# A change to a kernel

A Trainium2 kernel in raw Bass. Each change is traced through the code before it is run; then its result is given, and at the end why.

## The inputs

From the reference program:

~~~python
kernel_name = 'mk_metaformer_d1_conv_nchw768_r4_2f63f2'
_drawn_inputs = setup_inputs
def setup_inputs(seed: int=0):
    np.random.seed(seed)
    _w = jnp.asarray
    def _rec_inputs():
        import jax
        import jax.numpy as jnp
        _gk = jax.random.key(seed)
        x = -0.0002221 + 1 * jax.random.normal(jax.random.fold_in(_gk, 1), (8, 192, 16, 16), jnp.float32)
        return x
    x = _rec_inputs()
    def _L0_conv_setup():
        import jax, jax.numpy as jnp
        import numpy as np
        K = 7
        PAD = K // 2
        EPS = 1e-12
        def _offsets():
            offs = []
            offs += [(i, i) for i in range(K)]
            offs += [(i, K // 2) for i in range(K)]
            offs += [(i, K - 1 - i) for i in range(K)]
            offs += [(K // 2, i) for i in range(K)]
            return offs
        key = jax.random.key(seed)
        k1, k2, k3 = jax.random.split(key, 3)
        B, C, H, W = (8, 192, 16, 16)
        OUT_C = 192
        feature = jax.random.normal(k1, (B, C, H, W), dtype=jnp.float32)
        conv_w = jax.random.normal(k2, (OUT_C, C + 4 * K), dtype=jnp.float32) * 0.02
        conv_b = jax.random.normal(k3, (OUT_C,), dtype=jnp.float32) * 0.02
        return {'feature': feature, 'conv_w': conv_w, 'conv_b': conv_b}
    _L0_conv_all = _L0_conv_setup()
    _L0_conv_in = {k: v for k, v in _L0_conv_all.items() if k in ('conv_w', 'conv_b')}
    del _L0_conv_all
    def _L0_ffn_setup():
        import jax, jax.numpy as jnp
        import numpy as np
        E = 8
        TOP_K = 2
        CAP_RATIO = 1.2
        key = jax.random.key(seed)
        k1, k2, k3, k4 = jax.random.split(key, 4)
        B, L, D, H = (2, 512, 192, 512)
        x = jax.random.normal(k1, (B, L, D), dtype=jnp.float32)
        Wg = jax.random.normal(k2, (D, E), dtype=jnp.float32) * 0.02
        W1 = jax.random.normal(k3, (E, D, 2 * H), dtype=jnp.float32) * 0.02
        W2 = jax.random.normal(k4, (E, H, D), dtype=jnp.float32) * 0.02
        return {'x': x, 'Wg': Wg, 'W1': W1, 'W2': W2}
    _L0_ffn_all = _L0_ffn_setup()
    _L0_ffn_in = {k: v for k, v in _L0_ffn_all.items() if k in ('Wg', 'W1', 'W2')}
    del _L0_ffn_all
    return {'x': x, 'L0_conv_conv_w': _L0_conv_in['conv_w'], 'L0_conv_conv_b': _L0_conv_in['conv_b'], 'L0_ffn_Wg': _L0_ffn_in['Wg'], 'L0_ffn_W1': _L0_ffn_in['W1'], 'L0_ffn_W2': _L0_ffn_in['W2']}
def setup_inputs(seed=0):
    import zlib
    import numpy as np
    out = dict(_drawn_inputs(seed))
    spreads = {}
    factors = {'L0_conv_conv_b': 2.894, 'L0_ffn_Wg': 5.361, 'L0_ffn_W1': 4.639, 'L0_ffn_W2': 4.642}
    for name, (base, spread) in spreads.items():
        noise = np.random.default_rng([zlib.crc32(name.encode()), seed]).standard_normal(out[name].shape)
        drawn = base * np.exp(spread * noise) if base else spread * noise
        out[name] = jnp.asarray(drawn.astype(out[name].dtype))
    for name, factor in factors.items():
        out[name] = (out[name] * factor).astype(out[name].dtype)
    return out
~~~

## The kernel

This version passes the check below. Parts that the changes do not touch are left out, as marked.

~~~python
from contextlib import ExitStack
import numpy as np
import concourse.bass as bass
from concourse import mybir
F32 = mybir.dt.float32
F32R = mybir.dt.float32r
BF16 = mybir.dt.bfloat16
U32 = mybir.dt.uint32
I32 = mybir.dt.int32
ALU = mybir.AluOpType
ACT = mybir.ActivationFunctionType
AX_X = mybir.AxisListType.X
P = 128
IMAGES, C, SIDE = 8, 192, 16
PIXELS = SIDE * SIDE
TOKENS = IMAGES * PIXELS
CB = C - P
TILES = 4
GROUP = TILES * P
GROUPS = TOKENS // GROUP
K = 7
PAD = K // 2
NCORR = 4 * K
REACH = PAD * SIDE + PAD
SPAN = 2 * REACH + 1
SEEN = P + REACH
WIN = P + 2 * REACH
SKEW = WIN + 1
E, TOPK, H = 8, 2, 512
CAP = int(1.2 * TOKENS / E)
CHUNK = CAP + CAP % 2
CHUNKS = [(0, CHUNK), (CHUNK, 2 * CHUNK)]
USED = TOPK * CHUNK
SLOT_TILES = -(-USED // P)
# ... lines 35 to 39 left out
ROW = ROW_B2 + CB
NH = H // P
NW = C + 2 * E
TABLE = E * SLOT_TILES
C_IDENT = 0
C_UPPER = C_IDENT + P
C_IOTA = C_UPPER + P
C_MASK = C_IOTA + P
C_TOK = C_MASK + TILES * NCORR
# ... lines 49 to 83 left out
def metaformer_kernel(nc, x, conv_wt, conv_w, wg, w1, w2, consts, out):
    gram_dram = nc.dram_tensor("gram_dram", [GROUPS, TILES, P * SKEW], F32, kind="Internal").ap()
    rows_dram = nc.dram_tensor("rows_dram", [TOKENS, ROW], F32, kind="Internal").ap()
    with ExitStack() as ctx:
        def sb(name, shape, dt=F32):
            return ctx.enter_context(nc.sbuf_tensor(name, shape, dt))
        def sem(name):
            return ctx.enter_context(nc.semaphore(name))
        bank = [ctx.enter_context(nc.psum_tensor(f"bank{i}", [P, 512], F32)) for i in range(2)]
        low = ctx.enter_context(nc.psum_tensor("low", [P, 1024], F32))
        bank += [low[:, 0:512], low[:, 512:1024]]
        bank.append(ctx.enter_context(nc.psum_tensor("bank4", [P, 512], F32)))
        both = ctx.enter_context(nc.psum_tensor("both", [P, 1024], F32))
        bank += [both[:, 0:512], both[:, 512:1024]]
        bank.append(ctx.enter_context(nc.psum_tensor("bank7", [P, 512], F32)))
        conv_out = [o[:, :].rearrange("p (t n) -> p t n", t=TILES) for o in (both, both, low, both)]
        cst = sb("cst", [P, C_ALL])
        ident = cst[:, C_IDENT:C_IDENT + P]
        iota = cst[:, C_IOTA:C_IOTA + P]
        mask = cst[:, C_MASK:C_TOK].rearrange("p (t n) -> p t n", t=TILES)
# ... lines 104 to 106 left out
        before = sb("before", [P, P], BF16)
# ... lines 108 to 111 left out
        conv_a = sb("conv_a", [P, NW])
        conv_b = sb("conv_b", [CB + NCORR + 1, NW])
# ... lines 114 to 119 left out
        NT = GROUPS * TILES
        xt = sb("xt", [P, NT, C])
        f = pair("f", [P, TILES, C])
        fc = pair("fc", [P, TILES, CB + NCORR + 1])
        ct = sb("ct", [CB + NCORR + 1, GROUP])
        gram = pair("gram", [P, TILES, WIN])
        near = pair("near", [P, TILES, SPAN])
        picked = sb("picked", [P, TILES, NCORR])
# ... lines 128 to 135 left out
        q_a = sb("q_a", [P, NT])
        shift_a = sb("shift_a", [P, NT])
        norm = sb("norm", [P, NT])
        inv_norm = sb("inv_norm", [P, NT])
# ... lines 140 to 151 left out
        seen = sb("seen", [P, GROUPS, TOPK * E], BF16)
# ... lines 153 to 169 left out
        raw_2 = [sb(f"raw_2{b}", [P, NH * C]) for b in range(2)]
        hi_a = [sb(f"hi_a{b}", [P, 2 * H], F32R) for b in range(2)]
        hi_b = [sb(f"hi_b{b}", [P, 2 * H], F32R) for b in range(2)]
        w_2 = [sb(f"w_2{b}", [P, NH, 2, C], F32R) for b in range(2)]
        lo_a = [sb(f"lo_a{b}", [P, 2 * H], F32R) for b in range(2)]
        lo_b = [sb(f"lo_b{b}", [P, 2 * H], F32R) for b in range(2)]
        rows = [sb(f"rows{b}", [P, SLOT_TILES, ROW]) for b in range(2)]
        arg = sb("arg", [P, SLOT_TILES])
        th = sb("th", [P, SLOT_TILES])
# ... lines 179 to 185 stand in the diff
        sil = [sb(f"sil{b}", [P, CHUNK]) for b in range(2)]
        act = [sb(f"act{b}", [P, CHUNK]) for b in range(3)]
        ah = sb("ah", [P, NH, USED], F32R)
        al = sb("al", [P, NH, USED], F32R)
        y_part = pair("y_part", [P, C])
        y = sb("y", [P, SLOT_TILES, C])
        x_in = [sem(f"x_in{g}") for g in range(GROUPS)]
        cst_in = sem("cst_in"); conv_in = sem("conv_in"); gate_in = sem("gate_in")
        w_in = [sem(f"w_in{b}") for b in range(2)]
# ... lines 195 to 200 stand in the diff
        near_in = [sem(f"near_in{b}") for b in range(2)]
        corr_ready = sem("corr_ready"); c_turned = sem("c_turned"); ct_ready = sem("ct_ready")
        conv_done = sem("conv_done"); x1_ready = sem("x1_ready"); x1_out = sem("x1_out")
        var_b = sem("var_b"); sqrt_b = sem("sqrt_b"); tn_ready = sem("tn_ready")
        sums_done = sem("sums_done"); centered = sem("centered"); back_done = sem("back_done"); router_ready = sem("router_ready")
        picked_ready = sem("picked_ready"); spots_ready = sem("spots_ready"); table_done = sem("table_done")
        rows_out = sem("rows_out"); source_ready = sem("source_ready");
        choice_ready = sem("choice_ready"); place_done = sem("place_done"); tn_half = sem("tn_half")
        seen_ready = sem("seen_ready"); shift_ready = sem("shift_ready"); slot_ready = sem("slot_ready")
        w_hi = sem("w_hi"); w_lo = sem("w_lo"); rows_turned = sem("rows_turned")
        x_hi = sem("x_hi"); x_lo = sem("x_lo"); h_done = sem("h_done");
        sil_ready = sem("sil_ready"); act_ready = sem("act_ready")
        a_hi = sem("a_hi"); a_lo = sem("a_lo")
        arg_ready = sem("arg_ready"); th_ready = sem("th_ready"); wt_ready = sem("wt_ready")
        y_done = sem("y_done"); y_half = sem("y_half"); y_ready = sem("y_ready"); added = sem("added")
# ... lines 216 to 218 left out
        def pieces(b):
            r2, w2 = raw_2[b][:, :].rearrange("p (k n) -> p k n", k=NH), w_2[b]
            halves = [slice(0, H), slice(H, 2 * H)]
            return ([(raw_b[b][:, h], hi_b[b][:, h], lo_b[b][:, h]) for h in halves]
                    + [(raw_a[b][:, h], hi_a[b][:, h], lo_a[b][:, h]) for h in halves]
                    + [(r2[:, k, :], w2[:, k, 0, :], w2[:, k, 1, :]) for k in (slice(0, NH // 2), slice(NH // 2, NH))])
        TABLE_AT = TILES * TOPK * E
# ... lines 226 to 232 stand in the diff
            if go == 0:
                return 0, FRONT_TILES, 0, FRONT_TILES * P, bank[7], 0
            return FRONT_TILES, SLOT_TILES, FRONT_TILES * P, USED, bank[6], REST_B
        Y_BANK = [4, 5, 2, 3, 4]
# ... lines 237 to 245 left out
        def _(sp):
            xv = x.rearrange("(t p) c -> p t c", p=P)
            ov = out[0:TOKENS, :].rearrange("(t p) c -> p t c", p=P)
            def load_x(g):
                tiles = slice(g * TILES, (g + 1) * TILES)
                sp.dma_start(xt[:, tiles, :], xv[:, tiles, :]).then_inc(x_in[g], 16)
            load_x(0)
            load_x(1)
            sp.dma_start(cst[:, :], consts).then_inc(cst_in, 16)
# ... lines 255 to 260 left out
            sp.dma_start(conv_a[:, 0:C], conv_wt[0:P, :]).then_inc(conv_in, 16)
            sp.dma_start(conv_b[:, 0:C], conv_wt[P:, :]).then_inc(conv_in, 16)
            def load_weights(e, b):
                w1e = w1[bass.ds(e, 1), :, :].rearrange("e k n -> (e k) n")
                w2e = w2[bass.ds(e, 1), :, :].rearrange("e (k p) n -> (e p) k n", p=P)
                sp.dma_start(raw_b[b][0:CB, :], w1e[P:C, :]).then_inc(w_in[b], 16)
                sp.dma_start(raw_b[b][CB:P, :], w1e[P:C, :]).then_inc(w_in[b], 16)
                sp.dma_start(raw_a[b][:, :], w1e[0:P, :]).then_inc(w_in[b], 16)
                sp.dma_start(raw_2[b][:, :].rearrange("p (k n) -> p k n", k=NH), w2e).then_inc(w_in[b], 16)
            def gram_round(g):
                b, turn = g % 2, g // 2
                for h in range(2):
                    sp.wait_ge(gram_sb, 2 * g + h + 1)
                    sp.dma_start(gram_dram[g, 2 * h:2 * h + 2, 0:P * WIN].rearrange("t (p w) -> p t w", w=WIN),
                                 gram[b][:, 2 * h:2 * h + 2, :]).then_inc(gram_out[h][b], 16)
                if g >= 2:
                    sp.wait_ge(corr_ready, g - 1)
                for h in range(2):
                    sp.wait_ge(gram_out[h][b], 16 * (turn + 1))
                    sp.dma_start(near[b][:, 2 * h:2 * h + 2, :],
                                 gram_dram[g, 2 * h:2 * h + 2, :].rearrange("t (p s) -> p t s", s=SKEW)[:, :, 0:SPAN]
                                 ).then_inc(near_in[b], 16)
            def store_x1(g):
                sp.wait_ge(x1_ready, g + 1)
                tiles = slice(g * TILES, (g + 1) * TILES)
                sp.dma_start(ov[:, tiles, :], xt[:, tiles, :]).then_inc(x1_out, 16)
            def store_rows(g):
                to = rows_dram[g * GROUP:(g + 1) * GROUP, :].rearrange("(t p) r -> p t r", p=P)
                sp.wait_ge(tn_ready, g + 1)
                for h in range(2) if g + 1 == GROUPS else (1,):
                    t = slice(2 * h, 2 * h + 2) if g + 1 == GROUPS else slice(0, TILES)
# ... lines 292 to 303 stand in the diff
            store_rows(2)
            store_rows(3)
            store_x1(3)
            sp.wait_ge(rows_in[1][1], 16 * (SLOT_TILES - FRONT_TILES))
            def expert(e, half, b, first, last):
                if last or first:
                    return
                sp.wait_ge(w_lo, PIECES * e)
                load_weights(e + 1, 1 - b)
            experts(sp, expert)
            sp.wait_ge(x1_out, 16 * GROUPS)
            sp.wait_ge(added, 16 * SLOT_TILES * E)
        @block.gpsimd
        def _(pool):
            G = nc.gpsimd
            G.memset(eps_c[:, :], 1e-6)
            G.memset(eps_t[:, :], 1e-5)
            G.memset(ones[:, :], 1.0)
            G.memset(ones_f[:, :], 1.0)
            G.memset(seen[:, 0, :], 0.0)
            G.memset(conv_b[:, C + E:], 0.0).then_inc(fills, 1)
            for g in range(GROUPS):
                G.memset(ft_b[g], 0.0).then_inc(blank, 1)
            for b in range(2):
                edges = gram[b][:, :, :].rearrange("p t w -> p (t w)")
                for h in range(2):
                    at = 2 * h * WIN
                    G.memset(edges[:, at:at + REACH], 0.0)
# ... lines 332 to 368 stand in the diff
                    pool.wait_ge(rows_turned, 2 * (e - 1))
                    pool.wait_ge(arg_ready, e - 1)
                for t in range(SLOT_TILES):
                    n = e * SLOT_TILES + t
                    G.indirect_dma_start(
                        out=rows[b][:, t, :], out_offset=None, in_=rows_dram,
# ... lines 375 to 380 left out
            pool.wait_ge(x1_out, 16 * GROUPS)
            for e in range(E):
                if e + 2 < E:
                    gather(e + 2)
                for t in range(SLOT_TILES):
# ... lines 386 to 391 left out
                    nc.gpsimd.indirect_dma_start(
                        out=out, out_offset=bass.IndirectOffsetOnAxis(ap=goal[0:m, n:n + 1], axis=0),
                        in_=y[0:m, t, :], in_offset=None, compute_op=ALU.add).then_inc(added, 16)
        @block.scalar
        def _(s):
            def tiles(g):
                return slice(g * TILES, (g + 1) * TILES)
            def deviation(g):
                s.wait_ge(var_a, g + 1)
                nc.scalar.activation(sd_a[:, tiles(g)], mv_a[:, tiles(g), 1], ACT.Sqrt, bias=eps_c[:, :])
                nc.scalar.activation(len_a[:, tiles(g)], mv_a[:, tiles(g), 1], ACT.Sqrt,
                                     scale=float(C)).then_inc(sqrt_a, 1)
            def features(g):
                s.wait_ge(q_ready, g + 1)
# ... lines 406 to 429 stand in the diff
                    at = 2 * h * WIN + REACH
                    nc.scalar.copy(to[:, at:at + 2 * SEEN].rearrange("p (t w) -> p t w", t=2),
                                   bank[2 + h][:, :].rearrange("p (t w) -> p t w", t=2)[:, :, 0:SEEN]).then_inc(gram_sb, 1)
            def take_corr(g):
                s.wait_ge(c_turned, g + 1)
                nc.scalar.copy(ct[:, :], bank[4][0:CB + NCORR + 1, :]).then_inc(ct_ready, 1)
# ... lines 436 to 439 left out
            def normed(g):
                s.wait_ge(shift_ready, g + 1)
                for n in range(g * TILES, (g + 1) * TILES):
                    done = nc.scalar.activation(row[g][:, n - g * TILES, ROW_X:ROW_B2], xt[:, n, :], ACT.Identity,
# ... lines 444 to 446 left out
            def split_hi(half, b, which):
                raw, hi, _ = pieces(b)[which]
                if which == 0:
                    s.wait_ge(w_in[b], W_LOADS * (half + 1))
                nc.scalar.copy(hi, raw).then_inc(w_hi, 1)
            s.wait_ge(fills, 1)
            nc.scalar.activation(warm[:, :], eps_t[:, :], ACT.Sqrt)
# ... lines 454 to 486 stand in the diff
                tile, _, a, z, bank_b, off_b = go_cut(go)
                at = a - tile * P
                nc.scalar.copy(xh_a[:, a:z], bank[6][:, at:at + z - a]).then_inc(x_hi, 1)
                nc.scalar.copy(x_b[:, a:z], bank_b[:, off_b + at:off_b + at + z - a]).then_inc(x_hi, 1)
            slots_hi(0, 0)
            def expert(e, half, b, first, last):
                def hidden_hi(n):
                    c, j = BLOCKS[n]
                    lo, hi = CHUNKS[c]
                    s.wait_ge(act_ready, HT * e + n + 1)
                    nc.scalar.copy(ah[:, j, lo:hi], act[n % 3][:, 0:hi - lo]).then_inc(a_hi, 1)
                for n, (c, j) in enumerate(BLOCKS):
                    lo, hi = CHUNKS[c]
                    s.wait_ge(h_done, HT * e + n + 1)
                    if n >= 2 or not first:
                        s.wait_ge(act_ready, HT * e + n - 1)
                    nc.scalar.activation(sil[n % 2][:, 0:hi - lo], bank[2 * (n % 2) + 1][:, 0:hi - lo],
# ... lines 504 to 506 left out
                    if first and n == 2:
# ... lines 508 to 511 left out
                    if n in HI_AT and not last:
                        if n == 0 and not first:
                            s.wait_ge(y_done, SLOT_TILES * e)
                        split_hi(half if b == 0 else half + 1, 1 - b, HI_AT[n])
# ... lines 516 to 532 left out
                if not last:
                    split_hi(half if b == 0 else half + 1, 1 - b, PIECES - 1)
            experts(s, expert)
        @block.vector
        def _(v):
# ... lines 538 to 544 left out
            def stats(g):
                v.wait_ge(x_in[g], 16)
                for t in range(g * TILES, (g + 1) * TILES):
                    last = V.bn_stats(stat_a[:, t, :], xt[:, t, :])
                then(last)
                for t in range(g * TILES, (g + 1) * TILES):
                    last = V.bn_aggr(mv_a[:, t, :], stat_a[:, t, :])
                last.then_inc(var_a, 1)
            def scales(g):
                n = tiles(g)
                v.wait_ge(sqrt_a, g + 1)
                then(V.scalar_tensor_tensor(out=len_c[:, n], in0=sd_a[:, n], scalar=1e-12, in1=len_a[:, n],
                                            op0=ALU.mult, op1=ALU.max))
# ... lines 558 to 571 stand in the diff
                V.scalar_tensor_tensor(out=conv_b[0:CB, C + E:], in0=bank[4][0:CB, 0:E], scalar=-1.0 / C,
                                       in1=wg_b[:, :], op0=ALU.mult, op1=ALU.add).then_inc(centered, 1)
            def take_router():
                v.wait_ge(back_done, 1)
                V.tensor_copy(conv_a[:, C:C + E], bank[4][:, E:2 * E])
                V.tensor_copy(conv_b[:, C:C + E], bank[4][0:CB + NCORR + 1, 2 * E:3 * E]).then_inc(router_ready, 1)
            def combine(g):
                v.wait_ge(conv_done, g + 1)
                then(V.tensor_tensor(part[:, :, :], conv_out[g][:, :, C + E:NW],
                                     sd_a[:, tiles(g)].unsqueeze(2).broadcast_to([P, TILES, E]), ALU.mult))
                then(V.tensor_tensor(score[:, :, :], conv_out[g][:, :, C:C + E], part[:, :, :], ALU.add))
            def residual(g):
                for t in range(TILES):
                    n = g * TILES + t
                    last = V.scalar_tensor_tensor(out=xt[:, n, :], in0=conv_out[g][:, t, 0:C],
                                                  scalar=norm[:, n:n + 1], in1=xt[:, n, :],
                                                  op0=ALU.mult, op1=ALU.add)
                last.then_inc(x1_ready, 1)
            def stats_b(g):
                v.wait_ge(x1_ready, g + 1)
                for n in range(g * TILES, (g + 1) * TILES):
                    last = V.bn_stats(stat_b[:, n, :], xt[:, n, :])
# ... lines 594 to 597 left out
            def choose(g):
# ... lines 599 to 611 left out
                if g + 1 < GROUPS:
# ... lines 613 to 615 left out
                    V.tensor_tensor(seen[:, g + 1, :], seen[:, g, :], chosen[:, :], ALU.add).then_inc(seen_ready, 1)
            def find_slots(g):
# ... lines 618 to 623 left out
                V.tensor_tensor(slot[:, :], place[:, :], list_at, ALU.add).then_inc(slot_ready, 1)
# ... lines 625 to 629 left out
            def row_scales(g):
                v.wait_ge(sqrt_b, g + 1)
                then(V.reciprocal(rstd_b[:, tiles(g)], sd_b[:, tiles(g)]))
                V.scalar_tensor_tensor(out=shift_b[:, tiles(g)], in0=mv_b[:, tiles(g), 0], scalar=-1.0,
                                       in1=rstd_b[:, tiles(g)], op0=ALU.mult, op1=ALU.mult).then_inc(shift_ready, 1)
                then(V.tensor_tensor(unit[:, :], norm[:, tiles(g)], rstd_b[:, tiles(g)], ALU.mult))
                V.tensor_tensor(row[g][:, :, ROW_DIFF], gap[:, :], unit[:, :], ALU.mult).then_inc(tn_ready, 1)
            def spots(g):
# ... lines 638 to 640 left out
                then(V.tensor_tensor(deep_e[:, :, :], iota[:, 0:SLOT_TILES].unsqueeze(1).broadcast_to([P, n, SLOT_TILES]),
                                     deep[:, :].unsqueeze(2).broadcast_to([P, n, SLOT_TILES]), ALU.is_equal))
                V.tensor_tensor(lane_e[:, :, :], iota.unsqueeze(1).broadcast_to([P, n, P]),
                                lane[:, :].unsqueeze(2).broadcast_to([P, n, P]), ALU.is_equal)
                then(V.tensor_tensor(kept_e[:, :, :], deep_e[:, :, :],
                                     kept[:, :].unsqueeze(2).broadcast_to([P, n, SLOT_TILES]), ALU.mult))
                V.tensor_tensor(tile_e[:, :, :, :],
                                onehot[:, :, :, :].rearrange("p t k e -> p (t k) e").unsqueeze(3).broadcast_to([P, n, E, SLOT_TILES]),
                                kept_e[:, :, :].unsqueeze(2).broadcast_to([P, n, E, SLOT_TILES]),
                                ALU.mult).then_inc(spots_ready, 1)
            def indices():
                used = E * SLOT_TILES
                v.wait_ge(table_done, GROUPS)
                then(V.tensor_reduce(filled[:, :],
                                     bank[7][:, TABLE_AT:TABLE_AT + GROUPS * used].rearrange("p (g n) -> p n g", g=GROUPS),
                                     AX_X, ALU.add))
                V.tensor_scalar(source[:, :], filled[:, :], -1.0, 0.0, ALU.add, ALU.max).then_inc(source_ready, 1)
                then(V.scalar_tensor_tensor(out=vacant[:, :], in0=filled[:, :], scalar=0.0, in1=spare,
                                            op0=ALU.is_equal, op1=ALU.mult))
                V.scalar_tensor_tensor(out=goal[:, :], in0=vacant[:, :], scalar=-1.0, in1=filled[:, :],
# ... lines 661 to 678 stand in the diff
                residual(g)
                stats_b(g)
                if g + 1 < GROUPS:
                    find_slots(g)
                    row_scales(g)
# ... lines 684 to 688 left out
            def slots_lo(e, go):
                tile, _, a, z, bank_b, off_b = go_cut(go)
                at = a - tile * P
                v.wait_ge(x_hi, 4 * e + 2 * go + 1 + go)
                V.tensor_tensor(xl_a[:, a:z], bank[6][:, at:at + z - a], xh_a[:, a:z].bitcast(F32),
                                ALU.subtract).then_inc(x_lo, 1)
                v.wait_ge(x_hi, 4 * e + 2 * go + 2)
                V.tensor_tensor(x_b[CB:P, a:z], bank_b[CB:P, off_b + at:off_b + at + z - a], x_b[CB:P, a:z].bitcast(F32),
                                ALU.subtract).then_inc(x_lo, 1)
            def weights_lo(e, b, which):
# ... lines 699 to 706 stand in the diff
                    c, j = BLOCKS[n]
                    lo, hi = CHUNKS[c]
                    v.wait_ge(a_hi, HT * e + n + 1)
                    V.tensor_tensor(al[:, j, lo:hi], act[n % 3][:, 0:hi - lo], ah[:, j, lo:hi].bitcast(F32),
                                    ALU.subtract).then_inc(a_lo, 1)
                for n, (c, j) in enumerate(BLOCKS):
                    lo, hi = CHUNKS[c]
                    if n >= 3 or not first:
                        v.wait_ge(a_lo, HT * e + n - 2)
                    v.wait_ge(sil_ready, HT * e + n + 1)
                    V.tensor_tensor(act[n % 3][:, 0:hi - lo], bank[2 * (n % 2)][:, 0:hi - lo],
                                    sil[n % 2][:, 0:hi - lo], ALU.mult).then_inc(act_ready, 1)
                    if n >= 1:
                        hidden_lo(n - 1)
                    if n in LO_AT and not last:
                        weights_lo(e + 1, 1 - b, LO_AT[n])
                    if first and n == 2:
                        slots_lo(0, 1)
                    if n == 2:
                        V.tensor_tensor(arg[:, :], rows[b][:, :, ROW_DIFF], sign, ALU.mult).then_inc(arg_ready, 1)
                    if n == 5:
                        v.wait_ge(th_ready, e + 1)
                        V.tensor_scalar(wt[b][:, :], th[:, :], 0.5, 0.5, ALU.mult, ALU.add).then_inc(wt_ready, 1)
                hidden_lo(HT - 1)
                v.wait_ge(wt_ready, e + 1)
                def take_y(t):
# ... lines 733 to 735 left out
                    V.scalar_tensor_tensor(out=y[0:m, t, :], in0=bank[Y_BANK[t]][0:m, 0:C],
                                           scalar=wt[b][0:m, t:t + 1], in1=y_part[t % 2][0:m, :],
                                           op0=ALU.mult, op1=ALU.add).then_inc(y_ready, 1)
                if not first:
# ... lines 740 to 743 left out
                    return
                slots_lo(e + 1, 0)
                take_y(0)
                take_y(1)
# ... lines 748 to 753 stand in the diff
        def _(pe):
            T = nc.tensor
            BUSY_START, BUSY_END = 20, 24
            def keep_busy(n, idle):
                for _ in range(n):
                    T.matmul(idle[:, :], ones[:, :], ones[:, :].unsqueeze(1).broadcast_to([P, 4, P]),
                             start=True, stop=True)
            def turn_f(g):
                if g >= 1:
                    pe.wait_ge(ft_ready, g)
                if g == 1:
# ... lines 765 to 781 stand in the diff
                    win = slice(start, start + SEEN)
                    T.matmul(o, fa[:, own], fa[:, win], start=True, stop=False)
                    last = T.matmul(o, fb[:, own], fb[:, win], start=False, stop=True)
                    if t % 2:
                        last.then_inc(gram_done, 1)
# ... lines 787 to 811 stand in the diff
                T.matmul(bank[4][:, 0:E], ones_f[:, :], wg_a[:, :], start=True, stop=False)
                T.matmul(bank[4][:, 0:E], ones_f[0:CB, :], wg_b[:, :], start=False, stop=True).then_inc(sums_done, 1)
            def router_back():
                pe.wait_ge(centered, 1)
                for at, rows_of in ((E, slice(0, P)), (2 * E, slice(P, C + NCORR + 1))):
                    o = bank[4][0:rows_of.stop - rows_of.start, at:at + E]
                    T.matmul(o, back_a[:, rows_of], conv_a[:, C + E:], start=True, stop=False)
                    last = T.matmul(o, back_b[:, rows_of], conv_b[0:CB, C + E:], start=False, stop=True)
                last.then_inc(back_done, 1)
            def places(g):
                if g == 0:
                    pe.wait_ge(before_ready, 1)
                pe.wait_ge(choice_ready, g + 1)
                o = bank[7][:, 0:TILES * TOPK * E]
                picks = onehot[:, :, :, :].rearrange("p t k e -> p (t k e)")
                T.matmul(o, before[:, :], picks, start=True, stop=False)
                for d in range(1, TILES):
                    n = d * TOPK * E
                    T.matmul(o[:, n:], ones[:, :], picks[:, 0:TILES * TOPK * E - n], start=False, stop=False,
                             skip_group_check=True)
                if g >= 1:
                    pe.wait_ge(seen_ready, g)
                    pe.wait_ge(slot_ready, g)
                T.matmul(o, ones[:, :], seen[:, g, :].unsqueeze(1).broadcast_to([P, TILES, TOPK * E]),
                         start=False, stop=True).then_inc(place_done, 1)
            def fill_table(g):
                used = E * SLOT_TILES
                pe.wait_ge(spots_ready, g + 1)
                o = bank[7][:, TABLE_AT + g * used:TABLE_AT + (g + 1) * used]
                for n in range(TILES * TOPK):
                    last = T.matmul(o, lane_e[:, n, :], tile_e[:, n, :, :].rearrange("p e j -> p (e j)"),
                                    start=(n == 0), stop=(n == TILES * TOPK - 1))
                last.then_inc(table_done, 1)
            pe.wait_ge(fills, 1)
            keep_busy(BUSY_START, bank[0])
            pe.wait_ge(cst_in, 16)
            turn_f(0)
# ... lines 849 to 873 stand in the diff
            keep_busy(BUSY_END, bank[0])
            def turn_rows(e, half, b, go):
                start, end, _, _, bank_b, off_b = go_cut(go)
                pe.wait_ge(rows_in[b][go], 16 * (end - start) * (half + 1))
                if go == 1:
                    pe.wait_ge(x_lo, 4 * e + 1)
                for t in range(start, end):
                    at = (t - start) * P
                    T.transpose(bank[6][:, at:at + P], rows[b][:, t, ROW_X:ROW_X + P], ident)
                    last = T.transpose(bank_b[:, off_b + at:off_b + at + P], rows[b][:, t, ROW_B:], ident)
                last.then_inc(rows_turned, 1)
            turn_rows(0, 0, 0, 0)
            def expert(e, half, b, first, last):
                pe.wait_ge(w_lo, PIECES * e + W1_PIECES)
                for n, (c, j) in enumerate(BLOCKS):
                    lo, hi = CHUNKS[c]
                    if first and n == 2:
                        turn_rows(0, 0, 0, 1)
                    if n >= 2 or not first:
                        pe.wait_ge(act_ready, HT * e + n - 1)
                    if n == 1 and not first:
                        pe.wait_ge(y_ready, SLOT_TILES * e - 1)
                    for half_h in range(2):
                        o = bank[2 * (n % 2) + half_h][:, 0:hi - lo]
# ... lines 898 to 900 left out
                        T.matmul(o, hi_a[b][:, cols], xh_a[:, lo:hi], start=True, stop=False)
                        T.matmul(o, lo_a[b][:, cols], xh_a[:, lo:hi], start=False, stop=False)
# ... lines 903 to 910 left out
                def out_tile(t):
                    m = min(P, USED - t * P)
                    if t == 0:
                        pe.wait_ge(w_lo, PIECES * (e + 1))
# ... lines 915 to 956 left out
~~~

## The check

Each version is built for the chip and then run in the instruction-level simulator with its race detector on. The run must end, and the outputs must be finite and agree with the reference within bounds. A version can fail by a data race, a semaphore race, a deadlock, NaN or inf, wrong values, a read of memory that it has not written, or a refusal by the build. The simulator fills memory that was never written with NaN and refuses most reads of bytes that still belong to an earlier tile.

## Change 1, to the kernel above

~~~diff
--- before.py
+++ after.py
@@ -179,7 +179,8 @@
         wt = [sb(f"wt{b}", [P, SLOT_TILES]) for b in range(2)]
         ft_a = [sb(f"ft_a{g}", [P, GROUP])[:, :] for g in range(GROUPS)]
         ft_b = [sb(f"ft_b{g}", [P, GROUP])[:, :] for g in range(2)]
-        ft_b += [rows[0][:, :, :].rearrange("p t r -> p (t r)")[:, h * GROUP:(h + 1) * GROUP] for h in range(2)]
+        ft_b.append(rows[0][:, :, :].rearrange("p t r -> p (t r)")[:, 0:GROUP])
+        ft_b.append(rows[1][:, :, :].rearrange("p t r -> p (t r)")[:, 0:GROUP])
         xh_a = sb("xh_a", [P, USED], F32R)
         xl_a = sb("xl_a", [P, USED], F32R)
         x_b = sb("x_b", [P, USED], F32R)
@@ -195,6 +196,7 @@
         rows_in = [[sem(f"rows_in{b}_{go}") for go in range(2)] for b in range(2)]
         fills = sem("fills"); blank = sem("blank"); tail_ready = sem("tail_ready"); before_ready = sem("before_ready"); passed = sem("passed"); v_step = sem("v_step")
         var_a = sem("var_a"); sqrt_a = sem("sqrt_a"); q_ready = sem("q_ready"); norm_ready = sem("norm_ready"); f_ready = sem("f_ready")
+        f_back = sem("f_back"); front_turned = sem("front_turned"); ft_front = sem("ft_front"); tail_front = sem("tail_front")
         fc_copied = sem("fc_copied"); f_turned = sem("f_turned"); ft_ready = sem("ft_ready")
         gram_done = sem("gram_done"); gram_sb = sem("gram_sb")
         gram_out = [[sem(f"gram_out{h}_{b}") for b in range(2)] for h in range(2)]
@@ -226,7 +228,7 @@
         ROW_STORES = 2 * (GROUPS + 1)
         PIECES, W1_PIECES = 6, 4
         HI_AT = {0: 0, 2: 1, 3: 2, 5: 3, 6: 4}
-        LO_AT = {1: 0, 3: 1, 4: 2, 6: 3, 7: 4}
+        LO_AT = {1: 0, 3: 1, 4: 2, 6: 3}
         BLOCKS = [(c, j) for c in range(2) for j in range(NH)]
         REST_B = 2 * P
         def go_cut(go):
@@ -292,12 +294,14 @@
                     sp.wait_ge(tn_half, 2 * g + h + 1)
                     sp.dma_start(to[:, t, 0:ROW_B2], row[g][:, t, :]).then_inc(rows_out, 16)
                     sp.dma_start(to[:, t, ROW_B2:], row[g][:, t, ROW_B:]).then_inc(rows_out, 16)
-            for g in range(GROUPS):
-                gram_round(g)
+            gram_round(0)
+            gram_round(1)
             load_weights(0, 0)
+            gram_round(2)
             store_x1(0)
+            load_weights(1, 1)
             store_rows(0)
-            load_weights(1, 1)
+            gram_round(3)
             store_x1(1)
             store_rows(1)
             store_x1(2)
@@ -332,37 +336,50 @@
                     G.memset(edges[:, at + REACH + 2 * SEEN:at + 2 * WIN], 0.0).then_inc(blank, 1)
             def copy_f(g):
                 pool.wait_ge(f_ready, g + 1)
+                if g < 2:
+                    pool.wait_ge(f_back, g + 1)
                 if g >= 2:
                     pool.wait_ge(c_turned, g - 1)
                 G.tensor_copy(fc[g % 2][:, :, 0:CB], f[g % 2][:, :, P:C]).then_inc(fc_copied, 1)
+            def masked_inverse(g):
+                pool.wait_ge(norm_ready, g + 1)
+                if g >= 1:
+                    pool.wait_ge(corr_ready, g)
+                inv = inv_norm[:, g * TILES:(g + 1) * TILES].unsqueeze(2)
+                G.tensor_tensor(picked[:, :, :], mask, inv.broadcast_to([P, TILES, NCORR]),
+                                ALU.mult).then_inc(picked_ready, 1)
+                if g >= 2:
+                    pool.wait_ge(c_turned, g - 1)
+                G.tensor_copy(fc[g % 2][:, :, CB + NCORR:], inv)
             def correlations(g):
                 b = g % 2
-                if g >= 1:
-                    pool.wait_ge(corr_ready, g)
+                pool.wait_ge(picked_ready, g + 1)
                 pool.wait_ge(near_in[b], 32 * (g // 2 + 1))
                 for n, (start, pitch) in enumerate([(0, SIDE + 1), (PAD, SIDE),
                                                     (2 * PAD, SIDE - 1), (PAD * SIDE, 1)]):
-                    last = G.tensor_tensor(picked[:, :, n * K:(n + 1) * K],
+                    last = G.tensor_tensor(fc[b][:, :, CB + n * K:CB + (n + 1) * K],
                                            near[b][:, :, start:start + (K - 1) * pitch + 1:pitch],
-                                           mask[:, :, n * K:(n + 1) * K], ALU.mult)
-                last.then_inc(picked_ready, 1)
-                pool.wait_ge(norm_ready, g + 1)
-                if g >= 2:
-                    pool.wait_ge(c_turned, g - 1)
-                inv = inv_norm[:, g * TILES:(g + 1) * TILES].unsqueeze(2)
-                G.tensor_copy(fc[b][:, :, CB + NCORR:], inv)
-                pool.wait_ge(picked_ready, g + 1)
-                G.tensor_tensor(fc[b][:, :, CB:CB + NCORR], picked[:, :, :],
-                                inv.broadcast_to([P, TILES, NCORR]), ALU.mult).then_inc(corr_ready, 1)
+                                           picked[:, :, n * K:(n + 1) * K], ALU.mult)
+                last.then_inc(corr_ready, 1)
+            def weights_lo(which):
+                raw, hi, lo = pieces(0)[which]
+                pool.wait_ge(w_hi, which + 1)
+                G.tensor_tensor(lo, raw, hi.bitcast(F32), ALU.subtract).then_inc(w_lo, 1)
             copy_f(0)
+            pool.wait_ge(cst_in, 16)
+            masked_inverse(0)
             copy_f(1)
-            pool.wait_ge(cst_in, 16)
             correlations(0)
+            masked_inverse(1)
             copy_f(2)
             correlations(1)
+            masked_inverse(2)
             copy_f(3)
             correlations(2)
+            masked_inverse(3)
             correlations(3)
+            for n in range(PIECES):
+                weights_lo(n)
             def gather(e):
                 b = e % 2
                 if e >= 2:
@@ -406,24 +423,27 @@
                 if g >= 2:
                     s.wait_ge(f_turned, g - 1)
                     s.wait_ge(fc_copied, g - 1)
-                for t in range(TILES):
+                for t in range(2 if g < 2 else TILES):
                     n = g * TILES + t
                     last = nc.scalar.activation(f[g % 2][:, t, :], xt[:, n, :], ACT.Identity,
                                                 bias=shift_a[:, n:n + 1], scale=q_a[:, n:n + 1])
                 last.then_inc(f_ready, 1)
             def take_features(g):
+                if g == 0:
+                    s.wait_ge(front_turned, 1)
+                    nc.scalar.copy(ft_a[g][:, 0:2 * P], bank[0][:, 0:2 * P]).then_inc(ft_front, 1)
+                    s.wait_ge(f_turned, 1)
+                    nc.scalar.copy(ft_a[g][:, 2 * P:], bank[0][:, 2 * P:]).then_inc(ft_ready, 1)
+                    return
                 s.wait_ge(f_turned, g + 1)
-                if g == 0:
-                    nc.scalar.copy(ft_a[g], bank[0][:, :]).then_inc(ft_ready, 1)
-                    return
                 s.wait_ge(blank, g + 1)
                 nc.scalar.copy(ft_a[g], bank[0][:, :])
                 nc.scalar.copy(ft_b[g][0:CB, :], bank[1][0:CB, :]).then_inc(ft_ready, 1)
-            def take_gram(g):
+            def take_gram(g, halves=(0, 1)):
                 to = gram[g % 2][:, :, :].rearrange("p t w -> p (t w)")
-                if g == 0:
-                    s.wait_ge(blank, 2 * GROUPS)
-                for h in range(2):
+                for h in halves:
+                    if g == 0 and h == 0:
+                        s.wait_ge(blank, 2 * GROUPS)
                     if g >= 2:
                         s.wait_ge(gram_out[h][g % 2], 16 * (g // 2))
                     s.wait_ge(gram_done, 2 * g + h + 1)
@@ -454,33 +474,37 @@
             deviation(0)
             features(0)
             take_features(0)
+            take_gram(0, (0,))
             deviation(1)
+            take_gram(0, (1,))
             features(1)
+            take_features(1)
             deviation(2)
-            take_gram(0)
-            take_features(1)
+            take_gram(1, (0,))
             features(2)
+            take_gram(1, (1,))
             deviation(3)
-            take_gram(1)
+            take_corr(0)
+            features(3)
             take_features(2)
-            features(3)
-            take_corr(0)
             take_gram(2)
             take_corr(1)
             deviation_b(0)
             normed(0)
             take_features(3)
             take_gram(3)
+            take_corr(2)
             deviation_b(1)
-            take_corr(2)
             normed(1)
+            for n in range(PIECES // 2):
+                split_hi(0, 0, n)
+            take_corr(3)
             deviation_b(2)
-            take_corr(3)
             normed(2)
+            for n in range(PIECES // 2, PIECES):
+                split_hi(0, 0, n)
             deviation_b(3)
             normed(3)
-            for n in range(PIECES):
-                split_hi(0, 0, n)
             nc.scalar.activation(warm[:, :], eps_t[:, :], ACT.Silu)
             def slots_hi(e, go):
                 s.wait_ge(rows_turned, 2 * e + go + 1)
@@ -558,14 +582,24 @@
                 then(V.reciprocal(q_a[:, n], len_c[:, n]))
                 V.scalar_tensor_tensor(out=shift_a[:, n], in0=mv_a[:, n, 0], scalar=-1.0, in1=q_a[:, n],
                                        op0=ALU.mult, op1=ALU.mult).then_inc(q_ready, 1)
+                if g < 2:
+                    v.wait_ge(q_ready, g + 1)
+                    for t in range(2, TILES):
+                        at = g * TILES + t
+                        last = V.tensor_scalar(f[g][:, t, :], xt[:, at, :], q_a[:, at:at + 1], shift_a[:, at:at + 1],
+                                               ALU.mult, ALU.add)
+                    last.then_inc(f_back, 1)
                 V.tensor_tensor(inv_norm[:, n], q_a[:, n], sd_a[:, n], ALU.mult).then_inc(norm_ready, 1)
                 then(V.reciprocal(rstd_a[:, n], sd_a[:, n]))
                 then(V.tensor_tensor(norm[:, n], len_c[:, n], rstd_a[:, n], ALU.mult))
             def take_tail():
                 v.wait_ge(blank, 1)
+                v.wait_ge(front_turned, 1)
+                V.tensor_copy(ft_b[0][0:CB, 0:2 * P], bank[1][0:CB, 0:2 * P]).then_inc(tail_front, 1)
                 v.wait_ge(f_turned, 1)
-                V.tensor_copy(ft_b[0][0:CB, :], bank[1][0:CB, :]).then_inc(tail_ready, 1)
+                V.tensor_copy(ft_b[0][0:CB, 2 * P:], bank[1][0:CB, 2 * P:]).then_inc(tail_ready, 1)
             def center():
+                v.wait_ge(fills, 1)
                 v.wait_ge(sums_done, 1)
                 V.scalar_tensor_tensor(out=conv_a[:, C + E:], in0=bank[4][:, 0:E], scalar=-1.0 / C, in1=wg_a[:, :],
                                        op0=ALU.mult, op1=ALU.add)
@@ -661,18 +695,17 @@
                                        op0=ALU.add, op1=ALU.add).then_inc(source_ready, 1)
             stats(0)
             scales(0)
-            v.wait_ge(fills, 1)
+            take_tail()
+            stats(1)
+            scales(1)
+            center()
+            stats(2)
+            scales(2)
+            take_router()
+            stats(3)
+            scales(3)
             v.wait_ge(cst_in, 16)
             V.tensor_copy(before[:, :], cst[:, C_UPPER:C_UPPER + P]).then_inc(before_ready, 1)
-            stats(1)
-            take_tail()
-            scales(1)
-            stats(2)
-            scales(2)
-            center()
-            stats(3)
-            scales(3)
-            take_router()
             for g in range(GROUPS):
                 combine(g)
                 choose(g)
@@ -699,8 +732,6 @@
                 raw, hi, lo = pieces(b)[which]
                 v.wait_ge(w_hi, PIECES * e + which + 1)
                 V.tensor_tensor(lo, raw, hi.bitcast(F32), ALU.subtract).then_inc(w_lo, 1)
-            for n in range(PIECES):
-                weights_lo(0, 0, n)
             slots_lo(0, 0)
             def expert(e, half, b, first, last):
                 def hidden_lo(n):
@@ -748,6 +779,7 @@
                 slots_lo(e + 1, 1)
                 for t in range(2, SLOT_TILES):
                     take_y(t)
+                weights_lo(e + 1, 1 - b, PIECES - 2)
                 weights_lo(e + 1, 1 - b, PIECES - 1)
             experts(v, expert)
         @block.tensor
@@ -765,17 +797,25 @@
                     pe.wait_ge(tail_ready, 1)
                 pe.wait_ge(f_ready, g + 1)
                 for t in range(TILES):
+                    if t == 2 and g < 2:
+                        pe.wait_ge(f_back, g + 1)
                     T.transpose(bank[0][:, t * P:(t + 1) * P], f[g % 2][:, t, 0:P], ident)
                     last = T.transpose(bank[1][0:CB, t * P:(t + 1) * P], f[g % 2][:, t, P:C], ident)
+                    if t == 1 and g == 0:
+                        last.then_inc(front_turned, 1)
                 last.then_inc(f_turned, 1)
             def grams(g):
-                pe.wait_ge(ft_ready, g + 1)
-                if g == 0:
-                    pe.wait_ge(tail_ready, 1)
                 if g >= 1:
+                    pe.wait_ge(ft_ready, g + 1)
                     pe.wait_ge(gram_sb, 2 * g)
                 fa, fb = ft_a[g], ft_b[g]
                 for t in range(TILES):
+                    if g == 0 and t == 0:
+                        pe.wait_ge(ft_front, 1)
+                        pe.wait_ge(tail_front, 1)
+                    if g == 0 and t == 2:
+                        pe.wait_ge(ft_ready, 1)
+                        pe.wait_ge(tail_ready, 1)
                     o = bank[2 + t // 2][:, 256 * (t % 2):256 * (t % 2) + SEEN]
                     own = slice(t * P, (t + 1) * P)
                     start = t // 2 * PIXELS + t % 2 * (P - REACH)
@@ -787,25 +827,27 @@
             def turn_corr(g):
                 if g >= 1:
                     pe.wait_ge(ct_ready, g)
-                else:
-                    pe.wait_ge(router_ready, 1)
                 pe.wait_ge(fc_copied, g + 1)
                 pe.wait_ge(corr_ready, g + 1)
                 for t in range(TILES):
                     last = T.transpose(bank[4][0:CB + NCORR + 1, t * P:(t + 1) * P], fc[g % 2][:, t, :], ident)
                 last.then_inc(c_turned, 1)
-            def conv(g):
+            def conv_features(g):
                 if g == 0:
                     pe.wait_ge(conv_in, 32)
+                    pe.wait_ge(router_ready, 1)
                 if g in (1, 3):
                     pe.wait_ge(x1_ready, {1: 1, 3: 2}[g])
                 if g == 2:
                     pe.wait_ge(gram_sb, 2 * GROUPS)
+                for t in range(TILES):
+                    T.matmul(conv_out[g][:, t, 0:NW], ft_a[g][:, t * P:(t + 1) * P], conv_a[:, :],
+                             start=True, stop=False, skip_group_check=True)
+            def conv_rest(g):
                 pe.wait_ge(ct_ready, g + 1)
                 for t in range(TILES):
-                    o = conv_out[g][:, t, 0:NW]
-                    T.matmul(o, ft_a[g][:, t * P:(t + 1) * P], conv_a[:, :], start=True, stop=False)
-                    last = T.matmul(o, ct[:, t * P:(t + 1) * P], conv_b[:, :], start=False, stop=True)
+                    last = T.matmul(conv_out[g][:, t, 0:NW], ct[:, t * P:(t + 1) * P], conv_b[:, :],
+                                    start=False, stop=True, skip_group_check=True)
                 last.then_inc(conv_done, 1)
             def router_sums():
                 pe.wait_ge(gate_in, 64)
@@ -849,25 +891,29 @@
             grams(0)
             router_sums()
             turn_f(1)
+            router_back()
             grams(1)
-            router_back()
+            conv_features(0)
+            turn_corr(0)
+            conv_rest(0)
             turn_f(2)
-            turn_corr(0)
-            conv(0)
+            places(0)
             grams(2)
-            places(0)
             turn_corr(1)
-            conv(1)
+            conv_features(1)
+            conv_rest(1)
             turn_f(3)
+            fill_table(0)
             grams(3)
-            fill_table(0)
             places(1)
             turn_corr(2)
-            conv(2)
+            conv_features(2)
+            conv_rest(2)
             fill_table(1)
             places(2)
             turn_corr(3)
-            conv(3)
+            conv_features(3)
+            conv_rest(3)
             fill_table(2)
             places(3)
             fill_table(3)
~~~

### Trace

1. Hunks in order:
 - `ft_b[3]` moves from `rows[0]` to `rows[1]`.
 - New semaphores `f_back`, `front_turned`, `ft_front`, `tail_front`.
 - `LO_AT` loses piece 4, which is done after `take_y`.
 - The SP queue interleaves gram rounds, weight loads and stores.
 - Pool: `masked_inverse` fills `picked` first, `correlations` writes `fc` directly, and Pool takes the first six `w_lo` pieces.
 - Scalar: tiles 0 and 1 of `f` for g < 2, bank 0 of group 0 taken in halves, new call order.
 - Vector: tiles 2 and 3 of `f`, bank 1 of group 0 taken in halves, new order.
 - PE: `front_turned` after tile 1, split waits in `grams(0)`, `conv` split into `conv_features` and `conv_rest`, new order.

2. `ft_b[3]`. The view `[:, 0:GROUP]` takes 512 columns. CAP = 307, CHUNK = 308, USED = 616 and SLOT_TILES = 5. The former view reached 1024 columns of the same shape, so it fits. Could a gather overwrite it? The gather waits on lines partly left out. The printed `pool.wait_ge(x1_out, 16 * GROUPS)` comes after the first gathers, so it does not close this. `grams(3)` is the last printed reader, and it precedes `conv_rest(3)`, which feeds the last rows. Nothing printed shows a fault.

3. SP order. `gram_round(3)` now follows `store_rows(0)`. Does that close a cycle? `store_rows(0)` needs `tn_ready` 1 and the halves from `normed(0)`. Scalar runs `normed(0)` before `take_features(3)`. Vector's row scales for group 0 need `deviation_b(0)`, also earlier. `places(0)` on PE comes before `grams(2)`; its `before_ready` comes after `scales(3)`, which needs `deviation(3)`, and that follows `take_gram(1, (1,))`. No cycle.

4. Pool. `masked_inverse(g)` waits `norm_ready` g+1 and, for g >= 1, `corr_ready` g, so `picked` is free. `correlations` waits `picked_ready` g+1 and `near_in` 32, 32, 64, 64. The write to column CB+NCORR of `fc` for g >= 2 follows `c_turned` g-1. The product (mask × inv) × near matches the old one apart from rounding. The mask read follows `pool.wait_ge(cst_in, 16)`. The `fc` write for group 0 touches columns disjoint from the earlier copy. This closes.

5. `w_lo` now has two incrementers: Pool for pieces 0..5 and Vector afterwards. Could Vector's counts stand in for Pool's in `pe.wait_ge(w_lo, PIECES * (e + 1))`, value 6? Vector's first piece waits `w_hi` 7, which Scalar gives after `h_done` 1. PE reaches that only after `turn_rows(0, 0, 0, 0)`, which waits `rows_in`. Those gathers are issued on Pool after all six pieces. The Trainium skill's GPSIMD page warns that consecutive Pool instructions are not a barrier between cores, so this is a thin order, though the gathers come late. Possible at most, and far later than group 0.

6. Piece counts. For b with `not last`, `LO_AT` gives 0..3, then pieces 4 and 5 follow `take_y`, six in all. When `first` is true the lines lead through the same tail. PE needs only `W1_PIECES` = 4 plus the rest by out_tile. This closes.

7. Feature halves. Scalar writes `f[0][:, 0:2]` and Vector writes `f[0][:, 2:4]` after `v.wait_ge(q_ready, g + 1)`. `shift_a` carries that increment and precedes the read. PE waits `f_back` before tile 2, and Pool waits both. The readers of `f` are covered.

8. Turning group 0. PE issues tile 0 and tile 1 into banks 0 and 1, and increments `front_turned`. At t = 2 its only new wait is `pe.wait_ge(f_back, g + 1)`. It then transposes tile 2 to `bank[0][:, 256:384]` and `bank[1][0:64, 256:384]`, and tile 3 to columns 384:512.
 Meanwhile Scalar, after `s.wait_ge(front_turned, 1)`, reads `bank[0][:, 0:2 * P]`. Vector, after the same wait, reads `bank[1][0:CB, 0:2 * P]`. Is there any order between these reads and the tile 2 and 3 writes? `ft_front` and `tail_front` are waited on only in `grams(0)`, after the whole of `turn_f(0)`. `f_back` is incremented by Vector inside `scales(0)`, before `take_tail()`, so it orders neither copy before the writes. `f_turned` comes after the writes and gates only the second copies. Nothing orders them.

9. Are disjoint columns enough? The Trainium skill's PSUM page says two engines on one bank × 32-partition quadrant at once collide, disjoint columns included, and that the guard must be by bank and quadrant. Here bank 0 is shared on all four quadrants by a PE write and a Scalar read, and bank 1 on two quadrants by a PE write and a Vector read.
 Timing: Scalar's two activations take two pointer operands each, while Vector's two `tensor_scalar` ops run beside them, so `f_back` is probably already up when tile 1 ends. PE goes straight on to tiles 2 and 3 while the copies start. The overlap is the normal schedule.
 The earlier code is careful elsewhere: `slots_lo` waits `x_hi` one step higher for go = 1, where both reads share bank 6.

10. `conv_features`. `conv_out[g]` has tiles at 256-column steps, so t = 0 and 1 share one bank and t = 2 and 3 the next. The matmul for t = 0 has `start=True` and sets the bits of columns 0:208. The one for t = 1, also `start=True`, clears the bits of the whole 2 KiB bank and sets 256:464. Then `conv_rest` with `start=False` on t = 0 finds its bits clear and overwrites. The feature product of tiles 0 and 2 is lost in every group, and only the `ct` × `conv_b` part remains. `skip_group_check=True` hides the nested groups from the group check. The old order finished each tile before the next start. This gives finite wrong values with certainty.

11. Remaining PE waits. `turn_corr(0)` lost its `router_ready` wait, but `conv_features(0)` ahead of it on PE waits on it, so bank 4 is free after `take_router`. `conv_features(1)` and `conv_features(3)` keep the `x1_ready` waits, and `conv_features(2)` keeps `gram_sb` 8. `center` now waits `fills` itself. These close.

12. Two faults stand. The bank 0 and bank 1 collision happens in the first group's transposes, before any matmul of the convolution, and no wait orders it. The lost partial sums in step 10 come later and would show only at the output comparison. The forecast is a race report on the PSUM bank; if the collision were not reported, wrong values would follow.

Verdict before the run: it fails with a data race (chance of passing: 2 in 100).

### Result

The version failed with a data race.

~~~text
PsumBankConflict: PSUM bank conflict (core 0): DVE READ(bank1) and the earlier PE WRITE(bank1) both use PSUM bank 1, partitions 0-31, and nothing orders them: the earlier instruction is PE instruction #28 and engine DVE is only synchronized with PE instructions through #24.
Prior Instruction I-1927 :  PE Matmult out=[dt.float32@bank1_set+384:[[512, 64], [1, 128]]] in=[dt.float32@cst_set:[[581, 128], [1, 128]], dt.float32@f0_set+704:[[768, 128], [1, 64]]] start_tensor_calc=True stop_tensor_calc=True is_transpose=True tile_size=(128, 64) tile_position=(0, 0)  update:S[f_turned]++1
Current Instruction I-1136 : DVE TensorCopy wait:S[front_turned]>=1 out=[dt.float32@ft_b0_set:[[512, 64], [1, 256]]] in=[dt.float32@bank1_set:[[512, 64], [1, 256]]]  update:S[tail_front]++1
~~~

## Trying a fix

Step 8: I-1927 (PE #28) is tile 3's transpose at bank1+384; I-1136 waits only `front_turned`, after #24. PE must wait for `ft_front` and `tail_front` before tile 2. Step 10's cleared bits need one start per bank; step 5's mixed `w_lo` increments need a Vector wait.

~~~diff
--- before.py
+++ after.py
@@ -733,4 +733,5 @@
                 v.wait_ge(w_hi, PIECES * e + which + 1)
                 V.tensor_tensor(lo, raw, hi.bitcast(F32), ALU.subtract).then_inc(w_lo, 1)
+            v.wait_ge(w_lo, PIECES)
             slots_lo(0, 0)
             def expert(e, half, b, first, last):
@@ -800,4 +801,7 @@
                     if t == 2 and g < 2:
                         pe.wait_ge(f_back, g + 1)
+                    if t == 2 and g == 0:
+                        pe.wait_ge(ft_front, 1)
+                        pe.wait_ge(tail_front, 1)
                     T.transpose(bank[0][:, t * P:(t + 1) * P], f[g % 2][:, t, 0:P], ident)
                     last = T.transpose(bank[1][0:CB, t * P:(t + 1) * P], f[g % 2][:, t, P:C], ident)
@@ -843,5 +847,5 @@
                 for t in range(TILES):
                     T.matmul(conv_out[g][:, t, 0:NW], ft_a[g][:, t * P:(t + 1) * P], conv_a[:, :],
-                             start=True, stop=False, skip_group_check=True)
+                             start=(t % 2 == 0), stop=False, skip_group_check=True)
             def conv_rest(g):
                 pe.wait_ge(ct_ready, g + 1)
~~~

Both front copies depend only on `front_turned`, so the new PE waits close no cycle. Tiles 1 and 3 find bits cleared by tiles 0 and 2, overwrite, and the `ct` products then add. Pool's six `w_lo` pieces precede the gathers, so Vector's wait should end. The remaining risk is a second race hidden by the first, or one resting on left-out lines such as buffer aliases and gather waits. A pass is the likelier outcome. Chance of passing: 80 in 100.

The patched version passed the check.

The patched version passed in the simulator and was not run on a chip. The PE waits cure the overlap; they give up running tiles 2 and 3 beside the front copies. Writing those tiles to banks 5 and 6, still unused then, is another place to mend. The forecast's "depend only on `front_turned`" is false: `take_tail` also has `v.wait_ge(blank, 1)`, which closes no cycle. No run tested the `start` or `w_lo` hunk alone.

## Why change 1 failed

The rule goes by PSUM bank and 32-partition quadrant, disjoint columns included; the check applies it, and the Trainium skill's PSUM page states it. The kernel before the change copied each bank only after `f_turned`, behind all the transposes of the group.

A chip would be harmed where the accesses overlap: that page measured error 1004 and mostly wrong data for colliding readers.

The trace in hindsight. The forecast of a race report on the PSUM bank was right. Step 8 decided it, and step 9 added that disjoint columns do not help. Step 2 rested partly on left-out gather lines, and step 9's timing of `f_back` was a guess.

Step 10's lost sums are a real second fault by the PSUM page, though no run showed them. The patched version has `start=(t % 2 == 0)`. Step 5 doubted the order of two `w_lo` incrementers. The chain through the gathers proves issue, not completion, of Pool's last pieces. The patched version adds `v.wait_ge(w_lo, PIECES)`; neither run settles whether that wait was needed.

To carry over. When a PSUM bank's evacuation is split so that a copy starts before PE has finished with it, check that no later PE write goes to the same bank and quadrants without waiting for the copy, even at other columns. When accumulating matmuls are regrouped, recheck which `start=True` clears the shared bank's bits.
